# A change to a kernel

A Trainium2 kernel in raw Bass. Each change is traced through the code before it is run; then its result is given, and at the end why.

## The inputs

From the reference program:

~~~python
kernel_name = 'mk_decoder_preln_d1_seqx_r8_6490e1'
~~~

The reference program's inputs, by name, type and shape:

~~~text
x: float32 [16, 128, 256]
ctx_512: float32 [16, 128, 64]
L0_attn_Wr: float32 [256, 256]
L0_attn_br: float32 [256]
L0_attn_Wk: float32 [256, 256]
L0_attn_bk: float32 [256]
L0_attn_Wv: float32 [256, 256]
L0_attn_bv: float32 [256]
L0_attn_Wg: float32 [256, 256]
L0_attn_bg: float32 [256]
L0_attn_Wo: float32 [256, 256]
L0_attn_bo: float32 [256]
L0_attn_ln_g: float32 [256]
L0_attn_ln_b: float32 [256]
L0_attn_maa_k: float32 [256]
L0_attn_maa_v: float32 [256]
L0_attn_maa_r: float32 [256]
L0_attn_maa_g: float32 [256]
L0_attn_time_decay: float32 [32]
L0_attn_time_faaaa: float32 [32]
L0_xattn_Wq: float32 [256, 256]
L0_xattn_Wkv_expand: float32 [512, 64]
L0_xattn_Wout: float32 [256, 256]
L0_ffn_router_w: float32 [8, 256]
L0_ffn_w_gate: float32 [8, 256, 176]
L0_ffn_w_up: float32 [8, 256, 176]
L0_ffn_w_down: float32 [8, 176, 256]
L0_ffn_sw_gate: float32 [256, 704]
L0_ffn_sw_up: float32 [256, 704]
L0_ffn_sw_down: float32 [704, 256]
L0_ffn_shared_gate_w: float32 [256]
~~~

## The kernel

This version passes the check below. Parts that the changes do not touch are left out, as marked.

~~~python
from contextlib import ExitStack
import concourse.bass as bass
from concourse import mybir
F32 = mybir.dt.float32
F32R = mybir.dt.float32r
BF16 = mybir.dt.bfloat16
I32 = mybir.dt.int32
ALU = mybir.AluOpType
ACT = mybir.ActivationFunctionType
AX = mybir.AxisListType.X
P = 128
NEG = -1.0e30
def decoder_layer(nc, x, ctx_in, Wr, br, Wk, bk, Wv, bv, Wg, bg, Wo, bo, ln_g, ln_b,
                  maa_k, maa_v, maa_r, maa_g, time_decay, time_faaaa, Wq, Wkv, Wout,
                  router_w, w_gate, w_up, w_down, sw_gate, sw_up, sw_down, shared_gate_w, out):
    B, T, C = x.shape
    H = time_decay.shape[0]
    N = C // H
    L = ctx_in.shape[2]
    XH = 16
    XD = C // XH
    E, _, I = w_gate.shape
    SI = sw_gate.shape[1]
    KC = C // P
    GB = 4
    NG = B // GB
    GT = GB * T
    HT = GT // 2
    NR = E * I
    NF = NR + SI
    FB = -(-NF // P)
# ... lines 32 to 38 left out
    with es:
        def sb(name, shape, dt):
            return es.enter_context(nc.sbuf_tensor(name, shape, dt))
        def sb_with_view(name, view, shape):
            at = -(-nc.sbuf_base // 32) * 32
            t = sb(name, shape, F32R)
            return t, nc.alloc_sbuf_tensor_at(view, shape, F32, offset=at)
        def sem(name):
            return es.enter_context(nc.semaphore(name))
        ident = sb("ident", [P, P], F32)
        identb = sb("identb", [P, P], BF16)
        wA = sb("wA", [P, 4, KC, C], F32)
        wO = sb("wO", [P, KC, C], F32)
        wX = sb("wX", [P, 2, KC, C], F32)
        wK = sb("wK", [2 * L, 2 * C], F32)
        wGh = sb("wGh", [P, KC, FP], F32R)
        wUh = sb("wUh", [P, KC, FP], F32R)
        wGl, rawG = sb_with_view("wGl", "rawG", [P, KC, FP])
        wUl, rawU = sb_with_view("wUl", "rawU", [P, KC, FP])
        wDl, rawD = sb_with_view("wDl", "rawD", [P, FB, C])
        wDh, rawS = sb_with_view("wDh", "rawS", [P, FB, C])
# ... lines 60 to 66 stand in the diff
        cols = sb("cols", [P, 9, KC], F32)
        BR, BK, BG, LNG, LNB, MR, MK, MV, MG = range(9)
        mhalf = sb("mhalf", [P, GB], F32)
        rev = sb("rev", [P, E], F32)
        headvar = sb("headvar", [P, KC, H], F32)
        headsel = sb("headsel", [P, KC, P], F32)
        mcol = sb("mcol", [P, 4], F32)
        xcol = sb("xcol", [P, 2], F32)
        xTf, pexB = sb_with_view("xTf", "pexB", [P, 2, KC, GT])
        hT = sb("hT", [P, 2, 2, HT], F32R)
        res = sb("res", [P, 2, GB, C], F32)
        hb = sb("hb", [P, 2, HT], F32)
        CWS = 3
        cwb = sb("cwb", [P, CWS, HT], F32)
        st = sb("st", [P, 2, GB, 6], F32)
        mv = sb("mv", [P, 2, GB, 2], F32)
# ... lines 83 to 89 left out
        A = sb("A", [P, 10240], F32)
# ... lines 91 to 93 left out
        tokx = A[:, 2048:3072].rearrange("p (b c) -> p b c", b=GB)
# ... lines 95 to 97 left out
        VW = 4 * N
# ... lines 99 to 106 left out
        xvp = A[:, R2 + 2048:R2 + 4096].rearrange("p (b h n) -> p b h n", b=GB, h=XH)
        QT = GT // 2
# ... lines 109 to 119 left out
        yT = gact
        pex2 = pexB[:].rearrange("p z k n -> p (z k) n")
        bonus = pexB[:].rearrange("p z k n -> p (z k n)").rearrange("p (h t) -> p h t", h=H // 2)
        def score_base(g, b):
            return 4 * (b % 2) if g == 0 else 0
        def weights_of(g, b):
# ... lines 126 to 131 stand in the diff
        def small(n, w):
            taken[0] += n * w
            return S[:, taken[0] - n * w:taken[0]].rearrange("p (n w) -> p n w", n=n)
        lg = small(GB, E + 2)
        r_m = small(4, GB)
        r_a, r_o1, r_o2, r_l2 = (small(GB, E) for _ in range(4))
        r_z, r_e, r_d, r_w = (small(GB, 2) for _ in range(4))
        cw = small(GB, E + 1)
# ... lines 140 to 142 left out
        rec = S[:, 0:QT]
# ... lines 144 to 151 left out
        PSB = es.enter_context(nc.psum_tensor("bank", [P, 8, 512], F32))
        PS = [PSB[:, i, :] for i in range(8)]
# ... lines 154 to 208 left out
        y_normed = sem("y_normed")
        y_gated = sem("y_gated")
        ctx_turned = sem("ctx_turned")
# ... lines 212 to 218 stand in the diff
        wo_ready = sem("wo_ready")
        x1_ready = sem("x1_ready")
        xT1_act = sem("xT1_act")
# ... lines 222 to 228 left out
        nm_turned = sem("nm_turned")
        nmT_ready = sem("nmT_ready")
        t_ready = sem("t_ready")
# ... lines 232 to 238 stand in the diff
        xTf_hi = sem("xTf_hi")
        xTf_lo = sem("xTf_lo")
# ... lines 241 to 259 left out
        out_done = sem("out_done")
        R_EXP = 14
# ... lines 262 to 268 stand in the diff
        sq_raw = [rawS[:].rearrange("p j c -> p (j c)")[:, n * 512:(n + 1) * 512].rearrange("p (o i) -> p o i", o=KC) for n in range(7)]
        flatS = rawS[:].rearrange("p j c -> p (j c)")
        kv_raw = flatS[:, 3584:4096].rearrange("p (o d l) -> p o d l", o=4, d=2)
        rw_raw = flatS[0:E + 2, 4096:4096 + C]
# ... lines 273 to 338 left out
        def _(sp):
# ... lines 340 to 383 left out
            for g in range(NG):
# ... lines 385 to 391 left out
                if g + 1 < NG:
                    sp.wait_ge(vpad_ready, g * 8 + 8)
                    sp.wait_ge(y_part, g * 8 + 8)
                    sp.dma_start(tokx, x[(g + 1) * GB:(g + 2) * GB].rearrange("b t c -> t b c")).then_inc(x_in, 16)
# ... lines 396 to 417 left out
        def _(pool):
            done = [0]
            def made(ins):
                done[0] += 1
                ins.then_inc(consts, 1)
                pool.wait_ge(consts, done[0])
# ... lines 424 to 431 left out
            made(pool.memset(mhalf[:], -0.5))
            made(pool.memset(headvar[:], 1.0 / N))
            for base, sign in ((0, 1), (N - 1, -1)):
                made(pool.affine_select(out=headvar[:], in_=headvar[:], compare_op=ALU.is_ge, fill=0.0, base=base,
                                        pattern=[[sign * P, KC], [-sign * N, H]], channel_multiplier=sign))
            assert done[0] == HEADVAR_MADE, done[0]
            made(pool.memset(vpad, 0.0))
            VPAD_MADE = done[0]
            made(pool.memset(identb[:], 0.0))
            made(pool.affine_select(out=identb[:], in_=identb[:], compare_op=ALU.not_equal, fill=1.0, base=0,
                                    pattern=[[-1, P]], channel_multiplier=1))
# ... lines 443 to 451 stand in the diff
                i = 0 if s == 0 else 1
                pool.wait_ge(ln_mean[s], g * 4 + 4)
                pool.tensor_scalar(ve[:, i, :], mv[:, i, :, 1], LN_EPS, None, ALU.add).then_inc(ln_var[s], 1)
                pool.wait_ge(ln_var[s], g + 1)
                pool.tensor_tensor(rstd[:, i, :], ve[:, i, :], mhalf[:], ALU.pow).then_inc(ln_rstd[s], 1)
            layer_rstd(0, 0)
# ... lines 458 to 462 left out
            def receptance(g, u):
# ... lines 464 to 472 left out
                pool.tensor_tensor(rbd[:, u % 2, :, :], rT[:, m, b * T:(b + 1) * T].unsqueeze(1).to_broadcast([P, 4, T]),
                                   mcol[:].unsqueeze(2).to_broadcast([P, 4, T]), ALU.mult).then_inc(rbd_ready, 1)
# ... lines 475 to 490 left out
            def diagonal(n):
# ... lines 492 to 494 left out
                pool.tensor_tensor(decay[:, hs, :], decay[:, hs, :], bonus[:, n * H // 4:(n + 1) * H // 4, :], ALU.add).then_inc(decay_high, 1)
# ... lines 496 to 506 left out
            def ffn_tick(f, n):
                if split_late("pool", f + 1, n):
                    low_part(f, n - 1)
                if n < FN:
# ... lines 511 to 513 left out
                    pool.tensor_tensor(hb[:, c % 2, :], hb[:, c % 2, :], cwb[:, c % CWS, :], ALU.mult).then_inc(h_scaled, 1)
# ... lines 515 to 529 left out
            for g in range(NG):
                for u in range(2, 8):
# ... lines 532 to 534 left out
                    elif g == 0 and u == 3:
                        diagonal(1)
                    elif g == 0 and u >= 5:
# ... lines 538 to 540 left out
                pool.wait_ge(xres_in, g * 16 + 16)
                pool.tensor_tensor(res[:, g % 2], res[:, g % 2], boB[:].unsqueeze(1).to_broadcast([P, GB, C]), ALU.add).then_inc(xbo_ready, 1)
                point(g, "n0")
# ... lines 544 to 553 stand in the diff
                point(g, "n1")
                point(g, "n2")
                layer_rstd(1, g)
# ... lines 557 to 559 left out
                for b in range(GB):
                    point(g, f"x{b}a")
                    point(g, f"x{b}b")
                    for i in range(4):
                        pool.wait_ge(p_exp, g * 16 + 4 * b + i + 1)
# ... lines 565 to 575 stand in the diff
                layer_rstd(2, g)
                for name in ("r0", "r1", "r2", "r3"):
# ... lines 578 to 581 left out
            def scale_last(n):
# ... lines 583 to 585 left out
                pool.tensor_tensor(h, h, cwb_last[:, n % LAST_CW, :], ALU.mult).then_inc(h_scaled, 1)
# ... lines 587 to 595 left out
        def _(act):
            for n, src in enumerate(sq):
                act.dma_start(sq_raw[n], src.rearrange("(o p) i -> p o i", p=P)).then_inc(w_in[n], 16)
            act.wait_ge(decay_in, 16)
            act.activation(td, td, ACT.Exp).then_inc(td_exp, 1)
            def take_weight(n, dst):
                act.wait_ge(w_tp, n + 1)
                act.activation(dst, PS[W_BANK[n]][:, :].rearrange("p (i o) -> p i o", i=KC), ACT.Copy).then_inc(w_taken, 1)
# ... lines 604 to 606 left out
            def mixed_input(g):
                act.wait_ge(xn_turned[0], g * 4 + 4)
                act.wait_ge(edge_zero, g + 1)
                act.activation(xnT[:, 0, :, 1:T + 1], PS[2][:, :].rearrange("p (b t) -> p b t", b=GB), ACT.Copy).then_inc(xnT_act, 1)
# ... lines 611 to 623 left out
            def pad_v(g, u):
                half, b = u // 4, u % 4
                if u == 0:
                    act.wait_ge(v_ready, g * 2 + 2)
                    if g == 0:
                        act.wait_ge(consts, HEADVAR_MADE + 1)
                if u >= 2:
                    act.wait_ge(y_part, g * 8 + u - 1)
                act.activation(vpad[:, u % 2, :].rearrange("p (h n) -> p h n", n=VW)[:, :, 0:N],
                               vt[:, b, half * P:(half + 1) * P].rearrange("p (h n) -> p h n", n=N), ACT.Copy).then_inc(vpad_ready, 1)
# ... lines 634 to 676 left out
            def decay_powers(n):
# ... lines 678 to 680 left out
                for h in range(n * H // 2, (n + 1) * H // 2):
                    last = act.activation(decay[:, h, :], dist, ACT.Exp, scale=td[:, h:h + 1])
                last.then_inc(decay_exp, 1)
            def bonus_half(n):
                if n == 0:
                    act.wait_ge(row_in, 16 * 8)
                for h in range(n * H // 4, (n + 1) * H // 4):
                    last = act.activation(bonus[:, h, :], ident[:], ACT.Copy, scale=tf[:, H // 2 + h:H // 2 + h + 1])
                last.then_inc(bonus_made, 1)
# ... lines 690 to 698 left out
            act.activation(wK[:], PS[W_BANK[W_KV]][:, :], ACT.Copy).then_inc(w_taken, 1)
            act.wait_ge(w_tp, W_RT + 1)
            act.activation(wR[:], PS[W_BANK[W_RT]][:, 0:KC * (E + 2)].rearrange("p (k e) -> p k e", k=KC), ACT.Copy).then_inc(w_taken, 1)
            take_g(0)
            for g in range(NG):
# ... lines 704 to 717 left out
                act.activation(cT, PS[0][:, 0:HT], ACT.Copy).then_inc(cT_ready, 1)
# ... lines 719 to 721 left out
                for m in range(2):
                    for w in range(2):
                        act.activation(kbd[:, m, w, :].rearrange("p (q e t) -> p e q t", q=2, e=2),
                                       PSB[:, 1:3, m * HT:(m + 1) * HT].rearrange("p e (q t) -> p e q t", q=2), ACT.Copy,
                                       scale=xcol[:, w:w + 1]).then_inc(kbd_ready, 1)
# ... lines 727 to 731 left out
                act.activation(xT1[:, 0, :], PS[1][:, :], ACT.Copy).then_inc(xT1_act, 1)
                point(g, "n5")
                for m in range(2):
                    act.wait_ge(qp_ready, g * 2 + m + 1)
                    act.activation(qT[:, m, :], PS[3 + m][:, :], ACT.Copy, scale=float(XD) ** -0.5).then_inc(q_ready, 1)
                if g == 0:
                    act.activation(spare, mhalf[:, 0:1], ACT.Exp).then_inc(exp_table, 1)
                def take_maxima(b):
                    act.wait_ge(nm_turned, g * 4 + b + 1)
                    act.activation(nmT[:], PS[score_base(g, b)].bitcast(BF16)[:, 0:P], ACT.Copy).then_inc(nmT_ready, 1)
                def exponentials(b, banks):
                    for i in banks:
                        act.wait_ge(t_ready, g * 16 + 4 * b + i + 1)
                        if i == 0 and b and g:
                            act.wait_ge(o_part, g * 4 + b)
# ... lines 747 to 752 stand in the diff
                        exponentials(b, (0, 1))
                        take_maxima(b + 1)
                        exponentials(b, (2, 3))
# ... lines 756 to 761 stand in the diff
                        take_maxima(b)
# ... lines 763 to 768 stand in the diff
                point(g, "r0")
                point(g, "r1")
                act.wait_ge(xn_turned[2], g * 4 + 4)
                for k in range(2):
                    act.activation(xTf[:, 0, k, :], PS[k][:, :], ACT.Copy).then_inc(xTf_hi, 1)
# ... lines 774 to 778 left out
                act.activation(lgT, PS[0][:, 0:P], ACT.Copy).then_inc(route_copied, 1)
# ... lines 780 to 789 left out
                act.activation(cwT, PS[cw_bank(g)][0:E + 1, :], ACT.Copy).then_inc(cwT_ready, 1)
            for n in range(3, SILU_AHEAD):
                silu_last(n)
            for n in range(FN):
# ... lines 794 to 796 left out
                act.activation(hT_last[:, n % LAST_HT, 0, :], hb_last[:, n % LAST_HB, :], ACT.Copy).then_inc(h_hi, 1)
# ... lines 798 to 800 left out
        def _(pe):
            mm = nc.tensor.matmul
            def turn_weight(n):
# ... lines 804 to 807 left out
                if n == W_KV:
                    for o in range(4):
                        last = nc.tensor.transpose(bank[:, o * P:(o + 1) * P], kv_raw[:, o].rearrange("p d l -> p (d l)"), ident[:])
                elif n == W_RT:
                    for k in range(KC):
                        last = nc.tensor.transpose(bank[:, k * (E + 2):(k + 1) * (E + 2)], rw_raw[:, k * P:(k + 1) * P],
                                                   ident[0:E + 2, 0:E + 2])
                else:
                    for i in range(KC):
                        for o in range(KC):
                            last = nc.tensor.transpose(bank[:, i * C + o * P:i * C + (o + 1) * P],
                                                       sq_raw[n][:, o, i * P:(i + 1) * P], ident[:])
                last.then_inc(w_tp, 1)
            def turn_norm(s, g, src, bank):
                for b in range(GB):
                    pe.wait_ge(xn_ready[s], g * 4 + b + 1)
                    for k in range(KC):
                        last = nc.tensor.transpose(PS[bank + k][:, b * T:(b + 1) * T], src[:, b, k * P:(k + 1) * P], ident[:])
                    last.then_inc(xn_turned[s], 1)
            def idle_product(n, bank, early=False):
                for _ in range(n):
                    if early:
                        mm(PS[bank][:, 0:P], ident[:], ident[:], start=True, stop=True)
                    else:
                        mm(PS[bank][:, :], identb[:], identb[:].unsqueeze(1).to_broadcast([P, 4, P]), start=True, stop=True)
            RING = [4, 2, 3]
            def project(g, i):
                for m in range(2):
# ... lines 836 to 842 stand in the diff
                        pe.wait_ge(k_ready, g * 2 + n - 4)
                    elif n == 7:
                        pe.wait_ge(v_ready, g * 2 + 1)
                    for k in range(KC):
                        c = 2 * i + k
                        pe.wait_ge(xm_ready, g * 8 + c + 1)
                        if i == 2:
                            for b in range(2):
                                t = slice((2 * m + b) * T, (2 * m + b + 1) * T)
                                last = mm(bank[:, b * C:(b + 1) * C], xm[:, c % 4, t], wA[:, i, k, :],
                                          start=k == 0 and b == 0, stop=k == 1, skip_group_check=True)
                        else:
                            last = mm(bank[:, :], wA[:, i, k, m * P:(m + 1) * P], xm[:, c % 4, :], start=k == 0, stop=k == 1)
                    last.then_inc(proj_done, 1)
            def three(out_ap, wh, wl, xh, xl, start, stop, skip=False):
                mm(out_ap, wh, xh, start=start, stop=False, skip_group_check=skip)
                mm(out_ap, wh, xl, start=False, stop=False, skip_group_check=skip)
                return mm(out_ap, wl, xh, start=False, stop=stop, skip_group_check=skip)
            def gate_up(f, n):
# ... lines 862 to 875 left out
                for a, wh, wl in ((0, wGh, wGl), (HT, wUh, wUl)):
                    for k in range(KC):
                        last = three(bank[:, a:a + HT], wh[:, k, js], wl[:, k, js], xTf[:, 0, k, t], xTf[:, 1, k, t],
                                     k == 0, k == 1, True)
                last.then_inc(gu_ready, 1)
            def down(f, n):
# ... lines 882 to 887 left out
                for b in range(2):
# ... lines 889 to 892 left out
                    last = mm(o, lo[:, t], wDh[:, j, :], start=False, stop=j == FB - 1, skip_group_check=True)
                last.then_inc(down_done, 1)
# ... lines 895 to 919 left out
            for g in range(NG):
# ... lines 921 to 942 left out
                def mixed(u):
# ... lines 944 to 948 left out
                    for j in range(4):
                        for i in range(4):
                            a = (4 * i + j) * VW - j * N
                            last = mm(PS[4][32 * i:32 * i + 32, (b % 2) * T:(b % 2 + 1) * T], vpad[:, u % 2, a:a + VW],
                                      att[:, (u % 2) * 4 + i, j * T:(j + 1) * T], start=j == 0, stop=j == 3, skip_group_check=True)
                    last.then_inc(y_part, 1)
                def variance(e):
                    m, pair = e // 2, e % 2
                    pe.wait_ge(y_squared, g * 4 + e + 1)
                    for q in range(2):
                        b = 2 * pair + q
                        last = mm(PS[4][32 * b:32 * b + 32, (2 + m) * P:(3 + m) * P], headvar[:, m, :], y_sq[:, q * T:(q + 1) * T],
                                  start=True, stop=True, skip_group_check=True)
                    last.then_inc(var_done, 1)
# ... lines 963 to 973 left out
                for q in range(2):
                    last = nc.tensor.transpose(PS[0][:, q * T:(q + 1) * T], cx[:, 2 * q:2 * q + 2, :].rearrange("p b l -> p (b l)"), ident[:])
                last.then_inc(ctx_turned, 1)
                variance(3)
                pe.wait_ge(cT_ready, g + 1)
                for m in range(2):
                    for e in range(2):
                        rows = slice(L * e, L * e + L)
                        mm(PS[1 + e][:, m * HT:(m + 1) * HT], wK[rows, m * P:(m + 1) * P], cT[rows, :], start=m == 0, stop=True,
                           skip_group_check=True).then_inc(kp_ready, 1)
                for q in range(2):
                    for e in range(2):
                        rows = slice(L * e, L * e + L)
                        last = mm(PS[3 if e == 0 else 0][:, q * C:(q + 1) * C], cT[rows, q * T:(q + 1) * T], wK[rows, C:2 * C],
                                  start=q == 0, stop=True, skip_group_check=True)
                        if q == 1:
                            last.then_inc(vp_ready, 1)
                point(g, "n1")
                if g == 0:
                    pe.wait_ge(consts, CONSTS)
# ... lines 994 to 999 left out
                for m in range(2):
                    for b in range(GB):
                        rows = slice(32 * b, 32 * b + 32)
                        last = mm(PS[spread + b][:, m * P:(m + 1) * P], headsel[rows, m, :], gn_y[rows, :], start=True, stop=True,
                                  skip_group_check=True)
                    last.then_inc(rstd_spread, 1)
# ... lines 1006 to 1009 left out
                def out_projection(src, ready, w, banks, done):
                    for q in range(2):
# ... lines 1012 to 1017 stand in the diff
                                t = slice((2 * q + b) * T, (2 * q + b + 1) * T)
                                last = mm(PS[banks[q]][:, b * C:(b + 1) * C], src[:, k, t], w[:, k, :], start=k == 0 and b == 0,
                                          stop=k == 1, skip_group_check=True)
                        last.then_inc(done, 1)
                out_projection(gact, [(y_gated, g * 2 + 1), (y_gated, g * 2 + 2)], wO, (4, 0), wo_ready)
# ... lines 1023 to 1030 left out
                for m in range(2):
                    if m == 1:
                        pe.wait_ge(x1_ready, g * 2 + 1)
                    for k in range(KC):
                        last = mm(PS[3 + m][:, :], wX[:, 0, k, m * P:(m + 1) * P], xT1[:, k, :], start=k == 0, stop=k == 1)
                    last.then_inc(qp_ready, 1)
                def query_scores(b):
                    t = slice(b * T, (b + 1) * T)
                    for i in range(4):
# ... lines 1040 to 1046 stand in the diff
                            pe.wait_ge(p_exp, g * 16 + 4 * (b - 1) + i + 1)
                        mm(PS[score_base(g, b) + i][:, :], identb[:], maskS[:].unsqueeze(1).to_broadcast([P, 4, P]), start=True, stop=False,
                           skip_group_check=True)
                        if b == 0 and i == 2:
                            pe.wait_ge(q_ready, g * 2 + 2)
                    for m in range(2):
                        for i in range(4):
                            rows = slice(32 * i, 32 * i + 32)
                            mm(PS[score_base(g, b) + i][:, m * 2 * P:(m + 1) * 2 * P], qT[rows, m, t], kbd[rows, m, :, t], start=False, stop=True,
                               skip_group_check=True).then_inc(x_scored, 1)
# ... lines 1057 to 1060 left out
                def key_scores(b):
                    t = slice(b * T, (b + 1) * T)
                    pe.wait_ge(nmT_ready, g * 4 + b + 1)
                    for h in range(4):
                        for i in range(4):
                            rows = slice(32 * i, 32 * i + 32)
                            mm(PS[score_base(g, b) + i][:, h * T:(h + 1) * T], selc[rows, 4 * i + h:4 * i + h + 1].to_broadcast([32, P]), nmT[rows, :],
                               start=h == 0, stop=False, skip_group_check=True)
                    for h in range(4):
                        for i in range(4):
                            rows = slice(32 * i, 32 * i + 32)
                            last = mm(PS[score_base(g, b) + i][:, h * T:(h + 1) * T], kbd[rows, h // 2, h % 2, t], qT[rows, h // 2, t], start=False, stop=True,
                                      skip_group_check=True)
                            if h == 3:
                                last.then_inc(t_ready, 1)
# ... lines 1076 to 1090 stand in the diff
                    query_scores(1)
                    for b in (0, 2):
                        turn_maxima(b)
# ... lines 1094 to 1107 left out
                        key_scores(b)
                        point(g, f"x{b}c")
                        attend(b)
# ... lines 1111 to 1118 stand in the diff
                    assert n == FN - 1
                    gate_up(g - 1, n)
                turn_norm(2, g, tok2, 0)
# ... lines 1122 to 1129 left out
                for k in range(KC):
                    for z in range(2):
                        for b in range(GB):
                            last = mm(PS[0][32 * b:32 * b + E + 2, 0:P], wR[:, k, :], xTf[:, z, k, b * T:(b + 1) * T].bitcast(F32),
                                      start=k == 0 and z == 0, stop=k == 1 and z == 1, skip_group_check=True)
                last.then_inc(route_made, 1)
# ... lines 1136 to 1148 left out
                for b in range(GB):
                    last = nc.tensor.transpose(PS[cw_bank(g)][0:E + 1, b * T:(b + 1) * T], cw[:, b, :], ident[:])
                last.then_inc(cw_turned, 1)
# ... lines 1152 to 1162 left out
        def _(dve):
            tt, ts, stt = nc.vector.tensor_tensor, nc.vector.tensor_scalar, nc.vector.scalar_tensor_tensor
            def pair(bank):
                return bank[:, :].rearrange("p (b c) -> p b c", b=2)
            def half_stats(s, src, q):
                i = 0 if s == 0 else 1
                for b in (2 * q, 2 * q + 1):
                    nc.vector.bn_stats(st[:, i, b, :], src[:, b, :]).then_inc(ln_stats[s], 1)
# ... lines 1171 to 1175 left out
            def layer_stats(s, g, src):
                i = 0 if s == 0 else 1
                for b in range(GB):
                    nc.vector.bn_stats(st[:, i, b, :], src[:, b, :]).then_inc(ln_stats[s], 1)
# ... lines 1180 to 1189 stand in the diff
            nc.vector.tensor_reduce(mcol[:], headvar[:, 0, 0:P // N].rearrange("p (q j) -> p j q", j=4), AX, ALU.add).then_inc(head_step, 1)
            dve.wait_ge(head_step, 1)
            ts(mcol[:], mcol[:], float(N), None, ALU.mult).then_inc(mask_cols, 1)
            dve.wait_ge(mask_cols, 1)
            nc.vector.tensor_reduce(xcol[:], mcol[:].rearrange("p (w j) -> p w j", w=2), AX, ALU.add).then_inc(mask_cols, 1)
            dve.wait_ge(td_exp, 1)
            ts(td, td, 1.0e30, -1.0, ALU.min, ALU.mult).then_inc(td_neg, 1)
            dve.wait_ge(x_in, 16)
            layer_stats(0, 0, tokx)
            dve.wait_ge(bias_in, 16)
            bv_head = bvB[:].rearrange("p (h n) -> p h n", n=N)
            nc.vector.tensor_reduce(b_mean, bv_head, AX, ALU.add).then_inc(head_step, 1)
            dve.wait_ge(head_step, 2)
            ts(b_mean, b_mean, 1.0 / N, None, ALU.mult).then_inc(head_step, 1)
            layer_apply(0, 0, tokx, tokx)
            dve.wait_ge(head_step, 3)
            tt(bv_head, bv_head, b_mean.unsqueeze(2).to_broadcast([P, H, N]), ALU.subtract).then_inc(head_step, 1)
            def input_differences(g):
                dve.wait_ge(xn_turned[0], g * 4 + 4)
                dve.wait_ge(edge_zero, g + 1)
                nc.vector.tensor_copy(xnT[:, 1, :, 1:T + 1], PS[3][:, :].rearrange("p (b t) -> p b t", b=GB)).then_inc(xnT_dve, 1)
                dve.wait_ge(xnT_act, g + 1)
                tt(XX[:, 0], xnT[:, 0, :, 0:T], xnT[:, 0, :, 1:T + 1], ALU.subtract).then_inc(xx_ready, 1)
                dve.wait_ge(xnT_dve, g + 1)
                tt(XX[:, 1], xnT[:, 1, :, 0:T], xnT[:, 1, :, 1:T + 1], ALU.subtract).then_inc(xx_ready, 1)
            def mixed_input(g, c):
# ... lines 1216 to 1220 left out
                stt(xm[:, c % 4, :].rearrange("p (b t) -> p b t", b=GB), XX[:, k], cols[:, MR + i, k:k + 1],
                    xnT[:, k, :, 1:T + 1], ALU.mult, ALU.add).then_inc(xm_ready, 1)
            def take_v(g):
                for q in range(2):
# ... lines 1225 to 1229 left out
                    tt(vt[:, 2 * q:2 * q + 2, :], pair(PS[2 if q == 0 else 3]), bvB[:].unsqueeze(1).to_broadcast([P, 2, C]),
                       ALU.add).then_inc(v_ready, 1)
# ... lines 1232 to 1237 left out
            nc.vector.tensor_reduce(v_sum, by_head, AX, ALU.add).then_inc(head_step, 1)
            dve.wait_ge(head_step, 5)
            ts(v_mean, v_sum, 1.0 / N, None, ALU.mult).then_inc(head_step, 1)
# ... lines 1241 to 1251 left out
            for h in range(H // 2):
                stt(decay[:, h, :], ident[:], tf[:, h:h + 1], decay[:, h, :], ALU.mult, ALU.add).then_inc(decay_low, 1)
            def ffn_tick(f, n):
                if n - 3 in (FB - 1, FN - 1):
# ... lines 1256 to 1258 left out
                    tt(r, pair(PS[7]), r, ALU.add).then_inc(x3_ready, 1)
                if n < FN:
                    c = f * FN + n
                    dve.wait_ge(silu_done, c + 1)
                    tt(hb[:, c % 2, :], hb[:, c % 2, :], PS[5 + c % 2][:, HT:GT], ALU.mult).then_inc(gu_used, 1)
            def point(g, name):
# ... lines 1265 to 1267 left out
                else:
                    for n in LOW_AT.get(name, ()):
                        dve.wait_ge(f_hi, n + 1)
                        hi, lo, raw = split_part(n, False)
                        tt(lo, raw, hi.bitcast(F32), ALU.subtract).then_inc(f_lo[0], 1)
            for g in range(NG):
                X = res[:, g % 2]
                def weigh(u, i):
# ... lines 1276 to 1283 left out
                    tt(att[:, (u % 2) * 4 + i, :].rearrange("p (j t) -> p j t", j=4),
                       PS[SCORE_BANKS[(4 * u + i) % 7]][:, :].rearrange("p (j t) -> p j t", j=4),
                       decay[:, first:first + 4, :], ALU.mult).then_inc(pt_ready, 1)
# ... lines 1287 to 1289 left out
                def norm_step(n):
# ... lines 1291 to 1294 left out
                    else:
                        dve.wait_ge(gn_step, g * GN_STEPS + n)
                        n -= 1
                        if n == 0:
                            ins = tt(gn_var, PS[4][:, 3 * P:4 * P], gn_var, ALU.add)
                        elif n == 1:
                            ins = ts(gn_y.bitcast(I32), gn_var.bitcast(I32), 1, None, ALU.logical_shift_right)
                        elif n == 2:
                            ins = ts(gn_y.bitcast(I32), gn_y.bitcast(I32), -1.0, float(0x5F3759DF), ALU.mult, ALU.add)
                        elif n % 3 == 0:
                            ins = stt(gn_t, gn_y, -0.5, gn_var, ALU.mult, ALU.mult)
                        elif n % 3 == 1:
                            ins = tt(gn_t, gn_t, gn_y, ALU.mult)
                        else:
                            ins = stt(gn_y, gn_t, 1.5, gn_y, ALU.add, ALU.mult)
                    ins.then_inc(gn_step, 1)
                point(g, "n0")
# ... lines 1312 to 1318 stand in the diff
                            src = PS[3 if e == 0 else 0][:, :].rearrange("p (b h w d) -> p b h w d", b=2, w=2, d=XD)
                            dst = xvp[:, e:GB:2].rearrange("p b (h w) n -> p b h w n", w=2)
                            nc.vector.tensor_copy(dst[:, :, :, w, XD * w:XD * w + XD], src[:, :, :, w, :]).then_inc(xvp_ready, 1)
# ... lines 1322 to 1327 left out
                for m in range(2):
                    dve.wait_ge(rstd_spread, g * 2 + 2)
                    y3 = ysb[:, m, :].rearrange("p (b t) -> p b t", b=GB)
                    stt(y3, y3, cols[:, LNG, m:m + 1], PSB[:, 0 if g else 4:GB if g else 8, m * P:(m + 1) * P], ALU.mult, ALU.mult).then_inc(y_normed, 1)
                for m in range(2):
                    dve.wait_ge(y_normed, g * 2 + m + 1)
                    stt(gact[:, m, :], ysb[:, m, :], cols[:, LNB, m:m + 1], gact[:, m, :], ALU.add, ALU.mult).then_inc(y_gated, 1)
# ... lines 1335 to 1338 left out
                for q in range(2):
                    dve.wait_ge(wo_ready, g * 2 + q + 1)
                    tt(X[:, 2 * q:2 * q + 2, :], pair(PS[4 if q == 0 else 0]), X[:, 2 * q:2 * q + 2, :], ALU.add).then_inc(x1_ready, 1)
# ... lines 1342 to 1345 left out
                layer_apply(1, g, X, tok1)
# ... lines 1347 to 1350 left out
                def maxima(b):
# ... lines 1352 to 1358 left out
                        dve.wait_ge(nm_turned, g * 4 + b)
                    nm4 = nm[:].unsqueeze(1).to_broadcast([P, 4, XH])
# ... lines 1361 to 1386 stand in the diff
                    for b in range(GB):
# ... lines 1388 to 1400 stand in the diff
                for q in range(2):
                    dve.wait_ge(wout_ready, g * 2 + q + 1)
                    tt(X[:, 2 * q:2 * q + 2, :], pair(PS[q]), X[:, 2 * q:2 * q + 2, :], ALU.add).then_inc(x2_ready, 1)
# ... lines 1404 to 1412 left out
                layer_apply(2, g, X, tok2)
# ... lines 1414 to 1417 left out
                for k in range(2):
                    dve.wait_ge(xTf_hi, g * 2 + k + 1)
                    tt(xTf[:, 1, k, :], PS[k][:, :], xTf[:, 0, k, :].bitcast(F32), ALU.subtract).then_inc(xTf_lo, 1)
# ... lines 1421 to 1457 left out
                nc.vector.tensor_copy(cw[:, :, E:E + 1], r_w[:, :, 1:2]).then_inc(cw_ready, 1)
# ... lines 1459 to 1492 left out
~~~

## The check

Each version is built for the chip and then run in the instruction-level simulator with its race detector on. The run must end, and the outputs must be finite and agree with the reference within bounds. A version can fail by a data race, a semaphore race, a deadlock, NaN or inf, wrong values, a read of memory that it has not written, or a refusal by the build. The simulator fills memory that was never written with NaN and refuses most reads of bytes that still belong to an earlier tile.

## Change 1, to the kernel above

~~~diff
--- before.py
+++ after.py
@@ -60,7 +60,6 @@
         wR = sb("wR", [P, KC, E + 2], F32)
         maskS = sb("maskS", [P, P], BF16)
         selc = sb("selc", [P, XH], BF16)
-        onesp = sb("onesp", [P, 2, 2 * XD], F32)
         decay = sb("decay", [P, H, P], F32)
         bvB = sb("bvB", [P, C], F32)
         boB = sb("boB", [P, C], F32)
@@ -126,6 +125,9 @@
             return pex2 if g == 0 and b % 2 else pex
         def attend_bank(g, b):
             return score_base(g, b) if g == 0 else 4
+        def sums_of(g, b):
+            return hb[:, 0, :] if g == 0 and b % 2 else rec
+        SWAP = list(range(XD, 2 * XD)) + list(range(XD))
         tok2 = A[:, 5120:6144].rearrange("p (b c) -> p b c", b=GB)
         S = sb("S", [P, 400], F32)
         taken = [0]
@@ -212,7 +214,7 @@
         cT_ready = sem("cT_ready")
         kp_ready = sem("kp_ready")
         vp_ready = sem("vp_ready")
-        xvp_zero = sem("xvp_zero")
+        xvp_ones = sem("xvp_ones")
         kbd_ready = sem("kbd_ready")
         xvp_ready = sem("xvp_ready")
         xbo_ready = sem("xbo_ready")
@@ -232,7 +234,11 @@
         p_exp = sem("p_exp")
         p_ready = sem("p_ready")
         o_part = sem("o_part")
+        o_copied = sem("o_copied")
+        sums_ready = sem("sums_ready")
+        o_taken = sem("o_taken")
         rec_ready = sem("rec_ready")
+        rec_swapped = sem("rec_swapped")
         yT_ready = sem("yT_ready")
         wout_ready = sem("wout_ready")
         x2_ready = sem("x2_ready")
@@ -262,7 +268,7 @@
         R_STEPS = 20
         GN_STEPS = 13
         HEADVAR_MADE = 2 + 1 + 3
-        CONSTS = HEADVAR_MADE + 1 + 3 * GB + 2 + 2 + E + 9 + 3
+        CONSTS = HEADVAR_MADE + 1 + 3 * GB + 2 + 2 + E + 9
         block = es.enter_context(nc.Block())
         sq = [Wr, Wk, Wv, Wg, Wo, Wq, Wout]
         W_V, W_O, W_Q, W_OUT, W_KV, W_RT = 2, 4, 5, 6, 7, 8
@@ -443,9 +449,6 @@
             made(pool.memset(maskS[:], 0.0))
             made(pool.affine_select(out=maskS[:], in_=maskS[:], compare_op=ALU.is_ge, fill=NEG, base=0,
                                     pattern=[[-1, P]], channel_multiplier=1))
-            made(pool.memset(onesp[:], 0.0))
-            for w in range(2):
-                made(pool.memset(onesp[:, w, XD * w:XD * w + XD], 1.0))
             for n in range(E):
                 made(pool.memset(rev[:, n:n + 1], float(E - n)))
             def layer_rstd(s, g):
@@ -544,10 +547,10 @@
                 pool.wait_ge(y_part, g * 8 + 8)
                 for w in range(2):
                     other = slice(XD, 2 * XD) if w == 0 else slice(0, XD)
-                    pool.memset(xvp.rearrange("p b (h w) n -> p (b h) w n", w=2)[:, :, w, other], 0.0).then_inc(xvp_zero, 1)
+                    pool.memset(xvp.rearrange("p b (h w) n -> p (b h) w n", w=2)[:, :, w, other], 1.0).then_inc(xvp_ones, 1)
                 if g == 0:
                     pool.wait_ge(w_tp, 9)
-                    pool.wait_ge(xvp_zero, 2)
+                    pool.wait_ge(xvp_ones, 2)
                     for t in (wDh, wDl):
                         pool.memset(t[64:P, FB - 1, :].bitcast(F32), 0.0).then_inc(pads, 1)
                     pool.wait_ge(pads, 6)
@@ -565,11 +568,9 @@
                         e3 = weights_of(g, b)[:, i, :].rearrange("p (h t) -> p h t", h=4)
                         pool.affine_select(out=e3, in_=e3, compare_op=ALU.is_ge, fill=0.0, base=0,
                                            pattern=[[0, 4], [1, T]], channel_multiplier=-1).then_inc(p_ready, 1)
-                    if b == 0 and g == 0:
+                    if b == 0 and g + 1 < NG:
                         layer_rstd(0, g + 1)
                     point(g, f"x{b}c")
-                    if b == 1 and g + 1 < NG and g:
-                        layer_rstd(0, g + 1)
                 if g + 1 < NG:
                     zero_edge(g + 1)
                 point(g, "y0")
@@ -747,6 +748,15 @@
                         elif i == 0 and b >= 2:
                             act.wait_ge(o_part, g * 4 + b - 1)
                         act.activation(weights_of(g, b)[:, i, :], PS[score_base(g, b) + i][:, :], ACT.Exp).then_inc(p_exp, 1)
+                def first_heads(b):
+                    act.wait_ge(o_part, g * 4 + b + 1)
+                    if g and b:
+                        act.wait_ge(yT_ready, g * 4 + b)
+                    elif g == 0 and b >= 2:
+                        act.wait_ge(yT_ready, b - 1)
+                    src = PS[attend_bank(g, b)][:, 0:2 * P]
+                    act.activation(sums_of(g, b), src, ACT.Copy, scale=xcol[:, 1:2]).then_inc(o_copied, 1)
+                    act.activation(yT[:, :, b * T:(b + 1) * T], src.rearrange("p (m t) -> p m t", m=KC), ACT.Copy, scale=xcol[:, 0:1]).then_inc(o_copied, 1)
                 if g == 0:
                     for b in (0, 2):
                         take_maxima(b)
@@ -756,6 +766,8 @@
                         point(g, f"x{b}a")
                         exponentials(b + 1, range(4))
                         point(g, f"x{b}b")
+                        first_heads(b)
+                        first_heads(b + 1)
                 else:
                     for b in range(GB):
                         point(g, f"x{b}a")
@@ -763,6 +775,7 @@
                         point(g, f"x{b}b")
                         exponentials(b, range(4))
                         point(g, f"x{b}c")
+                        first_heads(b)
                 if g + 1 < NG:
                     mixed_input(g + 1)
                 point(g, "y0")
@@ -836,7 +849,7 @@
                     n = 2 * i + m
                     bank = PS[RING[n % 3]]
                     if n == 0 and g:
-                        pe.wait_ge(yT_ready, g * 4)
+                        pe.wait_ge(o_taken, g * 4)
                     elif n == 3 or n == 4:
                         pe.wait_ge(r_ready, g * 2 + n - 2)
                     elif n == 5 or n == 6:
@@ -1012,6 +1025,8 @@
                         for k in range(KC):
                             if q == 0:
                                 pe.wait_ge(*ready[k])
+                            elif done is wout_ready and k == 0:
+                                pe.wait_ge(yT_ready, g * 4 + 4)
                             elif g == 0 and src is gact and k == 0:
                                 pe.wait_ge(xvp_ready, 4)
                             for b in range(2):
@@ -1040,7 +1055,7 @@
                         if g == 0 and b >= 2:
                             pe.wait_ge(p_exp, g * 16 + 4 * (b - 2) + i + 1)
                             if i == 0:
-                                pe.wait_ge(yT_ready, g * 4 + b - 1)
+                                pe.wait_ge(o_taken, g * 4 + b - 1)
                         elif g == 0 and b == 1 and i == 0:
                             pe.wait_ge(q_ready, g * 2 + 2)
                         elif g and b:
@@ -1076,15 +1091,13 @@
                 def attend(b):
                     pe.wait_ge(p_ready, g * 16 + 4 * b + 4)
                     if b and g:
-                        pe.wait_ge(yT_ready, g * 4 + b)
+                        pe.wait_ge(o_taken, g * 4 + b)
                     for m in range(2):
-                        for s in range(2):
-                            for w in range(2):
-                                for i in range(4):
-                                    v = xvp[:, b, 8 * m + 2 * i + w, :] if s == 0 else onesp[:, w, :]
-                                    a = (2 * s + m) * T
-                                    last = mm(PS[attend_bank(g, b)][32 * i:32 * i + 32, a:a + T], v, weights_of(g, b)[:, i, (2 * m + w) * T:(2 * m + w + 1) * T],
-                                              start=w == 0, stop=w == 1, skip_group_check=True)
+                        for w in range(2):
+                            for i in range(4):
+                                a = (2 * w + m) * T
+                                last = mm(PS[attend_bank(g, b)][32 * i:32 * i + 32, a:a + T], xvp[:, b, 8 * m + 2 * i + w, :],
+                                          weights_of(g, b)[:, i, (2 * m + w) * T:(2 * m + w + 1) * T], start=True, stop=True, skip_group_check=True)
                     last.then_inc(o_part, 1)
                 if g == 0:
                     query_scores(0)
@@ -1111,8 +1124,9 @@
                 if g + 1 < NG:
                     turn_norm(0, g + 1, tokx, 2)
                 point(g, "y0")
-                pe.wait_ge(yT_ready, g * 4 + 4)
-                out_projection(yT, [(yT_ready, g * 4 + 4), (yT_ready, g * 4 + 4)], wX[:, 1], (0, 1), wout_ready)
+                if g == 0:
+                    pe.wait_ge(o_taken, 3)
+                out_projection(yT, [(yT_ready, g * 4 + 2), (yT_ready, g * 4 + 2)], wX[:, 1], (0, 1), wout_ready)
                 point(g, "r0")
                 if g:
                     n = ticks_at(g, "r1")[0]
@@ -1180,10 +1194,10 @@
                 dve.wait_ge(ln_stats[s], g * 4 + GB)
                 for b in range(GB):
                     nc.vector.bn_aggr(mv[:, i, b, :], st[:, i, b, :]).then_inc(ln_mean[s], 1)
-            def layer_apply(s, g, src, dst):
+            def layer_apply(s, g, src, dst, batches=range(GB)):
                 i = 0 if s == 0 else 1
                 dve.wait_ge(ln_rstd[s], g + 1)
-                for b in range(GB):
+                for b in batches:
                     ts(dst[:, b, :], src[:, b, :], mv[:, i, b, 0:1], rstd[:, i, b:b + 1], ALU.subtract, ALU.mult).then_inc(xn_ready[s], 1)
             nc.vector.memset(rw_raw, 0.0).then_inc(rw_zero, 1)
             dve.wait_ge(consts, HEADVAR_MADE)
@@ -1312,7 +1326,7 @@
                 for n in range(GN_STEPS):
                     norm_step(n)
                 def take_values():
-                    dve.wait_ge(xvp_zero, g * 2 + 2)
+                    dve.wait_ge(xvp_ones, g * 2 + 2)
                     for e in range(2):
                         dve.wait_ge(vp_ready, g * 2 + e + 1)
                         for w in range(2):
@@ -1361,26 +1375,36 @@
                     nc.vector.tensor_copy(nm2[:, :, 0, :], nm4).then_inc(nm_hi, 1)
                     dve.wait_ge(nm_hi, g * 4 + b + 1)
                     tt(nm2[:, :, 1, :], nm4, nm2[:, :, 0, :], ALU.subtract).then_inc(nm_ready, 1)
+                def second_heads(b):
+                    src, sums, y3 = PS[attend_bank(g, b)][:, 2 * P:4 * P], sums_of(g, b), yT[:, :, b * T:(b + 1) * T]
+                    dve.wait_ge(o_copied, (g * 4 + b) * 2 + 2)
+                    stt(sums, src, xcol[:, 0:1], sums, ALU.mult, ALU.add).then_inc(sums_ready, 1)
+                    stt(y3, src.rearrange("p (m t) -> p m t", m=KC), xcol[:, 1:2], y3, ALU.mult, ALU.add).then_inc(o_taken, 1)
                 def attended(b):
-                    dve.wait_ge(o_part, g * 4 + b + 1)
-                    if b:
-                        dve.wait_ge(yT_ready, g * 4 + b)
-                    nc.vector.reciprocal(rec, PS[attend_bank(g, b)][:, 2 * P:4 * P]).then_inc(rec_ready, 1)
+                    sums, y3 = sums_of(g, b), yT[:, :, b * T:(b + 1) * T]
+                    dve.wait_ge(sums_ready, g * 4 + b + 1)
+                    nc.vector.reciprocal(sums, sums).then_inc(rec_ready, 1)
                     dve.wait_ge(rec_ready, g * 4 + b + 1)
-                    tt(yT[:, :, b * T:(b + 1) * T], PS[attend_bank(g, b)][:, 0:2 * P].rearrange("p (m t) -> p m t", m=KC),
-                       rec.rearrange("p (m t) -> p m t", m=KC), ALU.mult).then_inc(yT_ready, 1)
+                    nc.vector.stream_shuffle(sums, sums, SWAP).then_inc(rec_swapped, 1)
+                    dve.wait_ge(rec_swapped, g * 4 + b + 1)
+                    dve.wait_ge(o_taken, g * 4 + b + 1)
+                    tt(y3, y3, sums.rearrange("p (m t) -> p m t", m=KC), ALU.mult).then_inc(yT_ready, 1)
                 if g == 0:
                     maxima(0)
                     maxima(1)
                     dve.wait_ge(x_in, 16 * (g + 2))
                     layer_stats(0, g + 1, tokx)
                     point(g, "x0a")
+                    second_heads(0)
+                    second_heads(1)
                     attended(0)
-                    attended(1)
                     maxima(2)
                     maxima(3)
                     layer_apply(0, g + 1, tokx, tokx)
+                    attended(1)
                     point(g, "x2a")
+                    second_heads(2)
+                    second_heads(3)
                     attended(2)
                     attended(3)
                 else:
@@ -1388,13 +1412,17 @@
                         maxima(b)
                         point(g, f"x{b}a")
                         point(g, f"x{b}b")
-                        if b == 1 and g + 1 < NG:
+                        if b:
+                            attended(b - 1)
+                        elif g + 1 < NG:
                             dve.wait_ge(x_in, 16 * (g + 2))
                             layer_stats(0, g + 1, tokx)
-                        if b == 2 and g + 1 < NG:
-                            layer_apply(0, g + 1, tokx, tokx)
                         point(g, f"x{b}c")
-                        attended(b)
+                        if b in (1, 2) and g + 1 < NG:
+                            layer_apply(0, g + 1, tokx, tokx, range(2 * b - 2, 2 * b))
+                        second_heads(b)
+                        if b == GB - 1:
+                            attended(b)
                 point(g, "y0")
                 if g + 1 < NG:
                     input_differences(g + 1)
~~~

### Trace

1. Hunks in order.
- `onesp` (256 B per partition) goes.
- `sums_of` and `SWAP` appear; `sums_of` uses `hb[:, 0, :]` and `rec`.
- `xvp_zero` becomes `xvp_ones`.
- Five semaphores are new: `o_copied`, `sums_ready`, `o_taken`, `rec_swapped`, and the renamed one.
- `CONSTS` falls by 3, and the three pool memsets of `onesp` go.
- The unused half of `xvp` is filled with 1.0.
- Pool `layer_rstd(0, g+1)` moves to b=0 for every g.
- ACT gains `first_heads`, which reads the attend bank and writes `sums` and `yT`.
- PE waits in `project`, `query_scores` and `attend` change to `o_taken`.
- `out_projection` waits per half.
- `attend` issues 16 products instead of 32.
- `layer_apply` takes batches.
- DVE gains `second_heads`, `attended` is rewritten, and its schedule moves.

2. Constants. The removed code made 1 + 2 = 3 `made` calls, and `CONSTS` loses 3. `HEADVAR_MADE` and `VPAD_MADE` come earlier and do not move. `onesp` had one printed reader, in `attend`, and it is gone. 256 bytes is a multiple of 32, so the `sb_with_view` offsets keep their alignment. Closed.

3. Does the layout of the products give the right result? The printed shapes (GT=512, T=128, KC=2, XH=16) give XD=16. For w=0 a head has values in columns 0:16 and ones in 16:32; w=1 is mirrored. `a = (2*w+m)*T` puts w=0 at bank columns 0:256 and w=1 at 256:512. Rows 32i+0..15 of the first half hold w=0 values and rows 32i+16..31 hold w=0 sums. The second half has w=1 sums in the low rows and values in the high rows. Each region is written once with `start=True`, so clearing the written bits of the bank's quadrant loses nothing: per the Trainium skill's PSUM page, only bits are cleared, not data.

4. Masks. `xcol` is built from `mcol` grouped by `(w j)`: column 0 is one where p%32 < 16, column 1 where p%32 ≥ 16. `first_heads` writes sums = first·xcol1 (w=0 sums in high rows, zero in low) and yT = first·xcol0. `second_heads` adds second·xcol0 to sums (w=1 sums in low rows) and second·xcol1 to yT. After both, every row of `sums` holds a positive softmax sum, since the causal diagonal is always kept; the reciprocal meets no zero. `SWAP` has 32 entries and exchanges rows 0..15 with 16..31, which puts 1/sum(w=0) over w=0 values and likewise w=1. The final row order, 32i+16w+d in chunk m, equals the old one.

5. Operand legality. `stt` has one PSUM input (`src`), one SBUF input and an SBUF `[P,1]` scalar. The PSUM page's limit of one PSUM tensor input is kept. ACT uses Copy with a `[P,1]` scale, as `kbd` already does. The shuffle is in place on [128,256] fp32 within each 32-row group; each column is permuted onto itself. The Trainium skill names a 32-way shuffle mode, and does not speak of in-place use; with identical input and output positions each column's input is read before its output leaves the pipeline.

6. Same-engine dependencies. The vector page warns that DRAIN does not protect a read after write. In `attended`, reciprocal waits `sums_ready`, shuffle waits `rec_ready`, and the product waits `rec_swapped` and `o_taken`. DVE's own write of `xcol` has no direct later DVE wait in print. ACT scales `kbd` by `xcol` before any `first_heads`, and DVE waits `o_copied` after that. The exact ACT wait on `mask_cols` is left out, but it orders an old read that already existed. Closed through ACT.

7. Reuse of `sums`, g=0. b=0 takes `rec`, b=1 `hb[:,0]`, b=2 `rec` after `yT_ready` ≥ 1 (attended(0)), b=3 `hb[:,0]` after `yT_ready` ≥ 2 (attended(1)). For g≥1, b≥1 waits `yT_ready` g*4+b, which is attended(b-1). For g≥1, b=0, `rec` overlaps the routing scratch in `S`. The last DVE access there precedes `cw_ready`; PE transposes `cw` and ACT takes the result into `cwT` before it reaches the next group. Closed. Does `hb` collide with the FFN? Its first use needs `xTf` of group 0, which needs `wout_ready`, hence `yT_ready` 4. Closed.

8. Could ACT's `rec` write meet DVE scratch of `maxima(b+1)`, since `rec` now stays live across it when g≥1? `nm[:]` is used as a tensor handle, unlike the bare views of `S`. The allocation lines are left out, so this stays a small doubt.

9. WAR on `yT`, which is `gact`. ACT writes it after `o_part`. PE read `gact` for `wO` earlier in its program order, and matmuls complete in order, so `o_part` covers those reads. DVE's earlier gating was awaited by PE through `y_gated`. Closed.

10. Banks, g=0. Attend banks are 0,4,0,4. `query_scores(2)` waits `o_taken` 1 and `query_scores(3)` waits 2; each follows ACT's reads through `o_copied` and DVE's two reads in queue order. ACT finishes both copies of b before DVE reads (`o_copied` = 2,4,6,8). For g ≥ 1, `attend(b)` with b ≥ 1 waits `o_taken` g*4+b before rewriting bank 4. `project` in group g waits `o_taken` g*4. Closed.

11. `out_projection`. Half 0 waits `yT_ready` g*4+2 and reads batches 0,1; half 1 waits g*4+4 at k=0. Bank 0 at g=0 held attend(2), and the added `o_taken` ≥ 3 clears it. Bank 1 held scores already exponentiated before attend(2)'s `p_ready`. For the `wO` call `done is wout_ready` is false, so the `xvp_ready` wait survives. DVE and ACT may be writing columns of batches 2,3 while PE reads 0,1: interleaved but disjoint bytes.

12. Deadlock, g=0. ACT: exps 0 and 1, then first_heads 0 and 1. DVE: second_heads(0), (1), attended(0), maxima(2), (3), apply, attended(1). `first_heads(3)` needs `yT_ready` 2, and attended(1) is ahead of second_heads(2) on DVE. `query_scores(3)` needs `o_taken` 2, which is ahead of maxima(3). A cycle would arise if PE held `query_scores(2)` before `key_scores(1)`, because first_heads(0) follows exponentials(1). Those PE lines are left out; no verdict is drawn from them.

13. Deadlock, g≥1. Middle trip b=1: DVE runs maxima(1), attended(0), apply(0,1), second_heads(1). ACT `first_heads(1)` needs attended(0), which waits on `sums_ready`, `rec_ready`, `rec_swapped` and `o_taken`, all raised by DVE. The apply needs pool `layer_rstd` at b=0, which needs `layer_stats` on DVE at b=0, before any wait on b=1. Last trip b=3: attended(2), second_heads(3), attended(3). No cycle in print.

14. Norm counts. `layer_apply` batches are 0..1 at b=1 and 2..3 at b=2, so `xn_ready[0]` still gains 4 per group. Slot i=0 of `mv` and `rstd` is disjoint from slot 1. `tokx` was awaited by `x_in` 16*(g+2) in `layer_stats`. Closed.

15. Weighing. No printed fault stands. The riskiest new access is ACT's write of `sums` and `yT` beside DVE and PE; it is closed by the `yT_ready` waits in `first_heads`, by `o_part`, and by `o_copied` toward DVE. The remaining doubts are the unseen PE order in group 0 and the unseen contents of `S`. The forecast is a pass.

Verdict before the run: it passes the check (chance of passing: 80 in 100).

### Result

The version passed the check. It also gave the right result on a Trainium2 chip.

## Why change 1 passed

A near version failed with a data race:

~~~text
PsumBankConflict: PSUM bank conflict (core 0): DVE READ(bank) and the earlier Activation READ(bank) both use PSUM bank 0, partitions 0-31, and nothing orders them: the earlier instruction is Activation instruction #116 and engine DVE is only synchronized with Activation instructions through #115.
Prior Instruction I-1738 : ACT Activation out=[dt.float32@A_set+3072:[[10240, 128], [512, 2], [1, 128]]] in=[dt.float32@bank_set:[[4096, 128], [1, 256]], 0, dt.float32@xcol_set:[[2, 128], [1, 1]], 0] func=ActivationFunctionType.Copy  update:S[o_copied]++1
[cut]
~~~

From that version to this one:

~~~diff
--- before.py
+++ after.py
@@ -1125,4 +1125,6 @@
                     turn_norm(0, g + 1, tokx, 2)
                 point(g, "y0")
+                if g == 0:
+                    pe.wait_ge(o_taken, 3)
                 out_projection(yT, [(yT_ready, g * 4 + 2), (yT_ready, g * 4 + 2)], wX[:, 1], (0, 1), wout_ready)
                 point(g, "r0")
@@ -1376,7 +1378,6 @@
                 def second_heads(b):
                     src, sums, y3 = PS[attend_bank(g, b)][:, 2 * P:4 * P], sums_of(g, b), yT[:, :, b * T:(b + 1) * T]
-                    dve.wait_ge(o_copied, (g * 4 + b) * 2 + 1)
+                    dve.wait_ge(o_copied, (g * 4 + b) * 2 + 2)
                     stt(sums, src, xcol[:, 0:1], sums, ALU.mult, ALU.add).then_inc(sums_ready, 1)
-                    dve.wait_ge(o_copied, (g * 4 + b) * 2 + 2)
                     stt(y3, src.rearrange("p (m t) -> p m t", m=KC), xcol[:, 1:2], y3, ALU.mult, ALU.add).then_inc(o_taken, 1)
                 def attended(b):
~~~

At g == 0, b == 0 or 2, the products of `attend` fill bank 0. ACT reads columns 0:256 of it twice in `first_heads`, and DVE reads columns 256:512 twice in `second_heads`. The columns are disjoint, but the bank and partitions are shared. The PSUM skill page gives the rule: two different engines may not access one bank and quadrant at the same time, reads against reads included.

`dve.wait_ge(o_copied, (g * 4 + b) * 2 + 2)` stands before the first `stt`, so both ACT reads are complete: the values are 2, 4, 6, 8 in group 0. The near version waited there for `+ 1` and put `+ 2` before the second `stt` only. That `+ 1` covers the data in `sums`, but leaves the second ACT copy free to run. The message names I-1738, an ACT Copy from bank 0, 256 columns, into the `A` tensor with an `o_copied` increment: the `yT` copy, #116, while DVE was synchronized only through #115. The DVE instruction is not named; it is likely the first `stt`, into `sums`.

In the other direction, PE waits on `o_taken` before `query_scores(2)`, `query_scores(3)` and, for g ≥ 1, each `attend(b)` with b ≥ 1. The repair also adds `pe.wait_ge(o_taken, 3)` at g == 0 before `out_projection` writes bank 0, which holds the products of `attend(2)`; the wait there for `yT_ready` of 2 covers only batches 0 and 1. The message does not report that hazard.

The trace in hindsight. The forecast was right. Step 10 decided it: "ACT finishes both copies of b before DVE reads (`o_copied` = 2,4,6,8)", which recounts correctly and is the order the near version lacked. Step 10 closed the point as a fact of order and did not say that read against read in one bank is itself the hazard. Step 7 (routing scratch), step 8 (scratch of `maxima`), step 6 (the ACT wait on `mask_cols`) and step 12 (PE order in group 0) rested on left-out lines. The pass settles the deadlock doubt of step 12 and shows no reported race on `rec`; the chip run also gave the right result with the in-place shuffle of step 5.

To carry over. When a change splits the reading of one PSUM bank between ScalarE and VectorE, check that the second engine's first read waits for the first engine's last read of that bank, even where the columns are disjoint and the data dependency needs only an earlier increment.
